# A change to a kernel

A Trainium2 kernel in raw Bass. Each change is traced through the code before it is run; then its result is given, and at the end why.

## The inputs

From the reference program:

~~~python
kernel_name = 'mk_lm_tower_d1_tok_ids1024_r4_73f45f'
~~~

The reference program's inputs, by name, type and shape:

~~~text
x: int32 [1, 2048]
L0_tok_token_table: float32 [12500, 128]
L0_tok_op_table: float32 [10, 128]
L0_tok_var_table: float32 [10, 128]
L0_tok_const_table: float32 [10, 128]
L0_tok_struct_table: float32 [10, 128]
L0_tok_special_table: float32 [12460, 128]
L0_attn_Wq: float32 [256, 1024]
L0_attn_Wk: float32 [256, 1024]
L0_attn_Wv: float32 [256, 1024]
L0_attn_Wproj: float32 [1024, 256]
L0_attn_q_rms_w: float32 [64]
L0_attn_k_rms_w: float32 [64]
L0_attn_omega: float32 [16]
L0_attn_u: float32 [16, 64]
L0_ffn_cn_w1: float32 [256, 256]
L0_ffn_cn_b1: float32 [256]
L0_ffn_cn_w2: float32 [256, 128]
L0_ffn_cn_b2: float32 [128]
L0_ffn_cn_w3: float32 [128, 64]
L0_ffn_cn_b3: float32 [64]
L0_ffn_cn_w4: float32 [64, 1]
L0_ffn_cn_b4: float32 [1]
L0_ffn_gc_w1: float32 [256, 128]
L0_ffn_gc_b1: float32 [128]
L0_ffn_gc_w2: float32 [128, 64]
L0_ffn_gc_b2: float32 [64]
L0_ffn_gc_w3: float32 [64, 1]
L0_ffn_gc_b3: float32 [1]
L0_ffn_adaptive_range: float32 [1]
~~~

## The kernel

This version passes the check below. Parts that the changes do not touch are left out, as marked.

~~~python
import concourse.bass as bass
from concourse import mybir
from contextlib import ExitStack
F32 = mybir.dt.float32
F32R = mybir.dt.float32r
F16 = mybir.dt.float16
BF16 = mybir.dt.bfloat16
I32 = mybir.dt.int32
U32 = mybir.dt.uint32
ALU = mybir.AluOpType
ACT = mybir.ActivationFunctionType
AX = mybir.AxisListType
T = 2048
HALF = 128
C = 256
H = 16
D = 64
P = 128
NT = T // P
NP = H // 2
BLK = 512
NB = T // BLK
TPB = BLK // P
# ... lines 24 to 32 left out
NC = 5
MAX_ROW = P - 1
S_RING, MX_RING, P_RING = 3, 2, 10
WST = 4
def at_least(eng, sem, value):
    if isinstance(value, int) and value <= 0:
        return
    eng.wait_ge(sem, value)
def block_tiles(b):
    return TPB * (b + 1)
BIAS_AT = [sum(block_tiles(x) for x in range(b)) for b in range(NB)]
STEPS = [(b, j) for b in range(NB) for j in range(block_tiles(b))]
NSTEP = len(STEPS)
MAXES = [(b, q, hd, ch) for b in range(NB) for q in range(TPB) for hd in range(2) for ch in range(b + 1)]
NMAX = len(MAXES)
MAX_END = [sum(m[0] <= b for m in MAXES) for b in range(NB)]
LEAD = NMAX - 2 * (NSTEP // 2)
def tower(nc, x, tok_table, op_table, var_table, const_table, struct_table, special_table,
# ... lines 51 to 55 left out
    with ctx:
# ... lines 57 to 67 left out
        ident16 = sb("ident16", [P, P], F16)
        identb = sb("identb", [P, P], BF16)
        mask_s = sb("mask_s", [P, P], BF16)
# ... lines 71 to 76 left out
        A1 = sb("A1", [P, 2, 2, T], F16)
        B1 = sb("B1", [P, 2, T], F16)
        BM = sb("BM", [P, 2, T], F16)
# ... lines 80 to 99 left out
        XN = sb("XN", [P, 2, C], F32, pre)
# ... lines 101 to 128 left out
        OT = sb("OT", [P, NP, T], F32)
        att = ExitStack()
        A2 = sb("A2", [P, 2, T], F16, att)
        B2 = sb("B2", [P, 2, T], F16, att)
        V = sb("V", [P, NT, P], F32, att)
        PB = sb("PB", [P, P_RING, BLK], F32, att)
        acc = sb("acc", [P, 2, 2, BLK], F32, att)
        lnr = sb("lnr", [P, BLK], F32, att)
        R = sb("R", [P, BLK], F32, att)
# ... lines 138 to 140 left out
        nm = sb("nm", [P, 2, 2, TPB], F16, att)
        mrow = sb("mrow", [2 * 2 * TPB, P], F16, att)
        ones = sb("ones", [P, D], F32, att)
        att.close()
        TT = sb("TT", [P, 2, T], F32)
# ... lines 146 to 174 left out
        def bank(n):
            return PS[:, n, :]
        QB, KB, VB = PS[:, 0:2, :], PS[:, 2:4, :], PS[:, 4:6, :]
        TA, TB = 6, 7
# ... lines 179 to 201 left out
        ld_a1 = [sem("ld_a1_0"), sem("ld_a1_1")]
        ld_bm = [sem(f"ld_bm_{c}") for c in range(NB)]
        ld_a2 = [sem(f"ld_a2_{c}") for c in range(NB)]
        ld_b = [sem(f"ld_b_{c}") for c in range(NB)]
        ld_v = [sem(f"ld_v_{c}") for c in range(NB)]
        s_done, exp_done, pv_done = sem("s_done"), sem("exp_done"), sem("pv_done")
        sums = [sem("sums_a"), sem("sums_b")]
        mx_done, mx_read = sem("mx_done"), sem("mx_read")
        nm_ready, mrow_in = sem("nm_ready"), sem("mrow_in")
        misc_done, misc_read = sem("misc_done"), sem("misc_read")
        r_ready, o_done = sem("r_ready"), sem("o_done")
# ... lines 213 to 229 left out
        def tiles(eng, step, per_chain=None, chain=None):
# ... lines 231 to 236 left out
            with eng.Fori(1, NT // 2 - 1) as n:
                if chain is not None:
                    chain.base = (n - 1) * (2 * per_chain) + base
                step(n * 2, 0, n)
                step(n * 2 + 1, 1, n)
            if chain is not None:
                assert chain.n == 2 * per_chain, chain.n
                chain.base, chain.n = base + (NT - 4) * per_chain, 0
            for t in range(NT - 2, NT):
# ... lines 246 to 251 stand in the diff
            return bank(5 + b % 2)
        MISC = 7
        PER_BODY = 2 * NSTEP
        T_AT = {4: (2,), 20: (3,), 32: (0, 1)}
        BLOCK_END = [BIAS_AT[b] + block_tiles(b) for b in range(NB)]
        MISC_USES = []
# ... lines 258 to 281 stand in the diff
            b, qt, hd, c = MAXES[m]
            return b, qt, hd, c, (P * (qt + 1) if c == b else BLK)
        block = ctx.enter_context(nc.Block())
        def add_up(e, eng, iv, k, hd):
            par, s_ = divmod(k, NSTEP)
            b, j = STEPS[s_]
            c0 = P * max(j - TPB * b, 0)
            done = iv * PER_BODY + k
            src = PB[:, (2 * k + hd) % P_RING, c0:]
# ... lines 291 to 299 stand in the diff
                eng.tensor_tensor(dst, dst, src, ALU.add).then_inc(sums[hd], 1)
        NCONST = 3 + 2 + H + NB
        @block.sync
        def _(sp_):
            e = sp_
            e.dma_start(ids[:, :], x.rearrange("o (t p) -> p (o t)", p=P), allow_slow_non_contiguous=True).then_inc(ld_ids, 16)
            for i, (tab, s) in enumerate(((op_table, ld_small), (var_table, ld_small2), (const_table, ld_small3), (struct_table, ld_small4))):
# ... lines 307 to 309 left out
            for dst, src in ((qwb, q_w), (kwb, k_w), (GL[:, NT, :], omega)):
                n = src.shape[0]
                dst = dst[:, :] if dst is qwb or dst is kwb else dst
                e.dma_start(dst, src.rearrange("(o n) -> o n", o=1).broadcast_to([P, n])).then_inc(ld_u, 16)
            n = 0
            for m, w in enumerate((wq, wk, wv)):
# ... lines 316 to 321 left out
            def store(t, r, n):
                at_least(e, v_copied, t + 1)
                e.dma_start(v_d[bass.ds(t * P, P), :], VS[:, r, :]).then_inc(v_stored[r], 16)
                if r == 0 and not (isinstance(t, int) and t == 0):
                    stage(n - 1)
            def stage(n):
                e.wait_ge(stq_filled, n * 4 + 4)
                e.dma_start(qT_d[:, :, bass.ds(n * (2 * P), 2 * P)].rearrange("h r t -> r h t"), STQ[:, :, :]).then_inc(q_stored, 16)
                e.wait_ge(stk_filled, n * 4 + 4)
                e.dma_start(kT_d[:, :, bass.ds(n * (2 * P), 2 * P)].rearrange("h r t -> r h t"), STK[:, :, :]).then_inc(k_stored, 16)
# ... lines 332 to 353 left out
            def chunk(c):
                return slice(BLK * c, BLK * (c + 1))
            def load_a1(q, r):
                e.dma_start(A1[0:D, r, :, :], kT_d[bass.ds(q * 2, 2), 0:D, :].rearrange("h r t -> r h t")).then_inc(ld_a1[r], 16)
                e.dma_start(A1[D:D + NC, r, :, :], c_d.rearrange("(h k) t -> k h t", k=NC)[:, bass.ds(q * 2, 2), :]).then_inc(ld_a1[r], 16)
            def high_queries(dst, q, c, s):
                e.dma_start(dst[0:D, :, chunk(c)], qT_d[bass.ds(q * 2, 2), D:P, chunk(c)].rearrange("h r t -> r h t")).then_inc(s, 16)
            def load_b(q, c):
                high_queries(B1, q, c, ld_b[c])
                e.dma_start(B2[:, :, chunk(c)], qT_d[bass.ds(q * 2, 2), :, chunk(c)].rearrange("h r t -> r h t")).then_inc(ld_b[c], 16)
            def load_kv(q, c):
                e.dma_start(A2[:, :, chunk(c)], kT_d[bass.ds(q * 2, 2), :, chunk(c)].rearrange("h r t -> r h t")).then_inc(ld_a2[c], 16)
                e.dma_start(V[:, TPB * c:TPB * (c + 1), :],
                            v_d[chunk(c), bass.ds(q * P, P)].rearrange("(j p) n -> p j n", p=P)).then_inc(ld_v[c], 16)
            def load_rows(blocks, count):
                e.wait_ge(misc_read, count)
                for i, b in enumerate(blocks):
                    for hd in range(2):
                        at = 2 * TPB * i + TPB * hd
                        e.dma_start(B1[MAX_ROW:MAX_ROW + 1, hd, chunk(b)], mrow[at:at + TPB, :]).then_inc(mrow_in, 16)
            load_a1(0, 0)
            for c in range(NB):
                high_queries(BM, 0, c, ld_bm[c])
# ... lines 377 to 415 stand in the diff
                e.dma_start(dbg[0], OT[:, :, :]).then_inc(fin, 16)
                e.wait_ge(fin, 16)
                return
            e.wait_ge(ffz, 5)
            loads = [(w1[:, :, :], cn_w1.rearrange("(a p) n -> p a n", p=P)), (w2[:, :, :], cn_w2.rearrange("(a p) n -> p a n", p=P)),
                     (w3[:, 0:D], cn_w3), (w4c[0:D, :], cn_w4), (gw1[:, :, :], gc_w1.rearrange("(a p) n -> p a n", p=P)),
                     (gw2[:, 0:D], gc_w2), (gw3c[0:D, :], gc_w3)]
            for i, (b_, n) in enumerate(((cn_b1[0:P], P), (cn_b1[P:C], P), (cn_b2, P), (cn_b3, D), (cn_b4, 0), (gc_b1, P), (gc_b2, D), (gc_b3, 0), (ada, 0))):
                src = b_.rearrange("(p o) -> p o", o=1) if n else b_.rearrange("(o n) -> o n", o=1).broadcast_to([P, 1])
                loads.append((bias[0:(n or P), i:i + 1], src))
            assert len(loads) == FF_LOADS
            for dst, src in loads:
                e.dma_start(dst, src).then_inc(ld_ff, 16)
            for b in range(NB):
                e.wait_ge(out_sum, 2 * (b + 1))
                e.dma_start(out[BLK * b:BLK * (b + 1), :].rearrange("(t p) c -> p t c", p=P), E[:, TPB * b:TPB * (b + 1), :]).then_inc(out_stored, 16)
            e.wait_ge(out_stored, 16 * NB)
        @block.gpsimd
        def _(e):
# ... lines 435 to 440 left out
            def idx(a, t):
                return bass.IndirectOffsetOnAxis(ap=a[:, t:t + 1].bitcast(U32), axis=0)
# ... lines 443 to 461 left out
            g.tensor_copy(ident16[:, :], ident[:, :]).then_inc(consts, 1)
            g.tensor_copy(identb[:, :], ident[:, :]).then_inc(consts, 1)
# ... lines 464 to 467 left out
            ch.inc(g.memset(mask_s[:, :], 0.0))
            ch.inc(g.memset(mask_m[:, :], 0.0))
            ch.wait(e)
            g.affine_select(out=mask_s[:, :], in_=mask_s[:, :], compare_op=ALU.is_ge, fill=NEG,
# ... lines 472 to 476 left out
            for b in range(NB):
                n = block_tiles(b)
                g.iota(off_i[:, BIAS_AT[b]:BIAS_AT[b] + n], pattern=[[P, n]], base=-BLK * b, channel_multiplier=1).then_inc(consts, 1)
            def set_rows(count, what):
                what().then_inc(rows_set, 1)
                e.wait_ge(rows_set, count + 1)
            def ramp(dst, pattern):
# ... lines 484 to 498 stand in the diff
                if t + 4 < NT:
                    gather(t + 4)
                e.wait_ge(kn_ready, t + 1)
                at_least(e, k_low, t)
                g.tensor_tensor(KW[:, :, :], KN[:, :, :],
                                wqk[:, :].rearrange("p (o d) -> p o d", o=1).broadcast_to([P, H, D]), ALU.mult).then_inc(kw_ready, 1)
                if t + 4 < NT:
                    gather_small(t + 4)
                e.wait_ge(k_high, t + 1)
                g.tensor_tensor(KT[:, r, :, D:P], KW[:, :, :], KT[:, r, :, 0:D], ALU.subtract).then_inc(k_low, 1)
                if t in rows:
                    e.wait_ge(k_low, t + 1)
                    set_rows(*rows[t])
# ... lines 512 to 520 stand in the diff
            for z in (w3, w4, gw2, gw3, bias):
                g.memset(z[:, :], 0.0).then_inc(ffz, 1)
            g.memset(sgn[:, :], 1.0).then_inc(ffz, 1)
            e.wait_ge(ffz, 6)
            g.memset(sgn[D:P, :], -1.0).then_inc(ffz, 1)
            def update(n, b):
                e.wait_ge(dw_ready, n + 1)
                sl = slice(BLK * b, BLK * (b + 1))
                g.tensor_tensor(TT[:, 1, sl], TT[:, 1, sl], dw[:, :], ALU.subtract).then_inc(t1_new, 1)
            with e.Fori(0, CYCLES) as cyc:
# ... lines 531 to 533 left out
        def _(e):
            a = nc.scalar
            for n in range(6):
                e.wait_ge(ld_w[n], 16)
                a.activation(wh[:, n % 2, n // 2, :], wst[:, n % WST, :], ACT.Copy).then_inc(wh_ready, 1)
                if n == 1:
# ... lines 540 to 544 left out
                    a.activation(XH[:, 0, :, :].rearrange("p a n -> p (a n)"), bank(TA)[:, C:2 * C], ACT.Copy).then_inc(xh_ready, 1)
                    e.wait_ge(u_sq, 1)
                    a.activation(un[:, :], un[:, :], ACT.Sqrt).then_inc(u_norm, 1)
            def evac_q(t, r, n, k):
                e.wait_ge(trq_done, t * 2 + k + 1)
                if k == 0 and r == 0:
                    at_least(e, q_stored, n * 16)
                a.activation(STQ[:, 8 * k:8 * k + 8, P * r:P * (r + 1)],
                             bank((TB, TA)[k]).bitcast(F16).rearrange("p (h n) -> p h n", n=P), ACT.Copy).then_inc(stq_filled, 1)
            def keys_high(t, r):
                e.wait_ge(kw_ready, t + 1)
                a.activation(KT[:, r, :, 0:D], KW[:, :, :], ACT.Copy).then_inc(k_high, 1)
            def step(t, r, n):
                first, last = isinstance(t, int) and t == 0, isinstance(t, int) and t == NT - 1
# ... lines 559 to 566 left out
                at_least(e, redk_done, t)
                a.activation(SQ[:, H:, :].rearrange("p h d -> p (h d)"), KB.rearrange("p a n -> p (a n)"), ACT.Square).then_inc(sqk_ready, 1)
                if not last:
                    e.wait_ge(xt_done, t + 2)
                    a.activation(XH[:, 1 - r, :, :].rearrange("p a n -> p (a n)"), bank(TA)[:, C:2 * C], ACT.Copy).then_inc(xh_ready, 1)
                e.wait_ge(redk_done, t + 1)
                a.activation(sr[:, :], ms[:, :], ACT.Sqrt, bias=eps_t[:, 0:1], scale=1.0 / D).then_inc(sr_ready, 1)
                if not first:
# ... lines 575 to 578 left out
                if not first:
                    evac_q(t - 1, 1 - r, n_before, 1)
                e.wait_ge(qn_ready, t + 1)
                a.activation(QT[:, r, :, D:P], QN[:, :, :], ACT.Copy).then_inc(q_high, 1)
                e.wait_ge(v_done, t + 1)
                at_least(e, v_stored[r], n * 16)
                a.activation(VS[:, r, :], VB.rearrange("p a n -> p (a n)"), ACT.Copy).then_inc(v_copied, 1)
# ... lines 586 to 588 left out
            a.activation(na[:, :, :], na[:, :, :], ACT.Exp).then_inc(sp_exp, 1)
            e.wait_ge(sp_exp, 1)
            a.activation(na[:, :, :], na[:, :, :], ACT.Ln, bias=1.0).then_inc(sp_ln, 1)
            keys_high(NT - 1, 1)
            evac_q(NT - 1, 1, NT // 2 - 1, 0)
            evac_q(NT - 1, 1, NT // 2 - 1, 1)
            for k, tb in enumerate((TA, TB)):
                e.wait_ge(ct_done, k + 1)
                a.activation(CT[:, 1024 * k:1024 * (k + 1)], bank(tb)[0:NC * H, :].bitcast(F16), ACT.Copy).then_inc(ct_copied, 1)
            if stop == "B":
# ... lines 599 to 609 stand in the diff
                    q = iv * 2 + par
                    if s_ == 0:
                        a.activation(bts[:, par, :, :], BT[:, bass.ds(q * 2, 2), :], ACT.Copy).then_inc(ac, 1)
                        e.wait_ge(ac, q + 1)
# ... lines 614 to 635 stand in the diff
                for half in range(2):
                    e.wait_ge(x2t_done, t + 1)
                    a.activation(TT[:, half, P * t:P * (t + 1)], bank(2 + t % 2)[:, P * half:P * (half + 1)], ACT.Copy,
                                 accum_out=gm[:, half, t:t + 1]).then_inc(tt_copied, 1)
            for t in range(NT):
                e.wait_ge(bn2_ready, t + 1)
# ... lines 642 to 647 left out
            for i, (f, b_, s) in enumerate(((ACT.Gelu, bias[:, 5:6], 1.0), (ACT.Gelu, bias[:, 6:7], 1.0), (ACT.Tanh, halfb[:, 1:2], 0.5))):
                e.wait_ge(g_mm, i + 1)
                a.activation(gv[:, i:i + 1], bank(5)[:, 0:1], f, bias=b_, scale=s).then_inc(g_act, 1)
            def gelu1(n):
                for half in range(2):
                    e.wait_ge(l_done[0], n * 2 + half + 1)
                    at_least(e, l_done[1], n)
                    a.activation(h1[:, half, :], bank(half), ACT.Gelu, bias=bias[:, half:half + 1]).then_inc(a_done[0], 1)
            def gelu2(n):
                e.wait_ge(l_done[1], n + 1)
                at_least(e, l_done[2], n)
                a.activation(h2[:, :], bank(2), ACT.Gelu, bias=bias[:, 2:3]).then_inc(a_done[1], 1)
            def gelu3(n):
                e.wait_ge(l_done[2], n + 1)
                at_least(e, l_done[3], n)
                a.activation(h3[:, :], bank(3), ACT.Gelu, bias=bias[:, 3:4]).then_inc(a_done[2], 1)
            def tanh(n):
                e.wait_ge(l_done[3], n + 1)
                at_least(e, cp_made, n)
                a.activation(th[:, :], bank(4), ACT.Tanh, bias=halfb[:, 0:1], scale=0.5).then_inc(a_done[3], 1)
# ... lines 668 to 680 left out
        def _(e):
            pe = nc.tensor
            def xt(t_plus, r):
                e.wait_ge(xn_ready, t_plus)
                for half in range(2):
                    last = pe.transpose(bank(TA)[:, C + P * half:C + P * (half + 1)], XN[:, r, P * half:P * (half + 1)], ident[:, :])
                last.then_inc(xt_done, 1)
            def project(dst, m, r, chunks):
                for ck in chunks:
                    k = 0
                    for half in range(2):
                        for xs, ws in ((XH, wh), (XH, wl), (XL, wh)):
                            last = pe.matmul(dst[:, ck, :], xs[:, r, half, :], ws[:, half, m, 512 * ck:512 * (ck + 1)],
# ... lines 694 to 696 left out
            def transposes(src, r, k, done):
                for h in range(8):
                    last = pe.transpose(bank((TB, TA)[k]).bitcast(F16)[:, P * h:P * (h + 1)], src[:, r, 8 * k + h, :], ident16[:, :])
# ... lines 700 to 704 left out
            def keys(t, r):
# ... lines 706 to 710 left out
            def step(t, r, n):
                first, last_t = isinstance(t, int) and t == 0, isinstance(t, int) and t == NT - 1
# ... lines 713 to 726 left out
                for half in range(2):
                    for xs, ws in ((XH, wgh), (XH, wgl), (XL, wgh)):
                        last = pe.matmul(bank(TA)[:, 0:H], xs[:, r, half, :], ws[:, half, :], start=k == 0, stop=k == 5)
                        k += 1
                last.then_inc(g_done, 1)
# ... lines 732 to 737 left out
                at_least(e, v_copied, t)
                project(VB, 2, r, (0,))
                if not first:
# ... lines 741 to 745 left out
                if not first:
                    keys(t - 1, 1 - r)
# ... lines 748 to 753 left out
            keys(NT - 1, 1)
            e.wait_ge(cp_ready, 2)
            for k, tb in enumerate((TA, TB)):
                e.wait_ge(stk_filled, 2 * NT)
                for t in range(8):
                    last = pe.transpose(bank(tb).bitcast(F16)[0:NC * H, P * t:P * (t + 1)],
                                        CP[:, 8 * k + t, :, :].rearrange("p h n -> p (h n)"), ident16[:, :])
                last.then_inc(ct_done, 1)
            if stop == "B":
                return
            def max_unit(m, r):
                b, qt, hd, c, n = max_shape(m)
                dst = mx_bank(m)[:, 0:n]
                q0 = BLK * b + P * qt
                last = pe.matmul(dst, BM[:, hd, q0:q0 + P], A1[:, r, hd, BLK * c:BLK * c + n], start=True, stop=c != b)
                if c == b:
# ... lines 770 to 776 stand in the diff
            for m in range(LEAD):
                if m in BLOCK_STARTS:
                    e.wait_ge(ld_bm[MAXES[m][0]], 16)
# ... lines 780 to 847 stand in the diff
                e.wait_ge(x2_ready, t + 1)
                at_least(e, tt_copied, 2 * t - 2)
                for half in range(2):
                    last = pe.transpose(bank(2 + t % 2)[:, P * half:P * (half + 1)], X2[:, t % 2, P * half:P * (half + 1)], ident[:, :])
                last.then_inc(x2t_done, 1)
            e.wait_ge(ld_wp, 16)
            e.wait_ge(att_over, 1)
            for t in range(NT):
                at_least(e, h_added, t - 1)
                for pair in range(NP):
                    last = pe.matmul(bank(t % 2)[:, 0:C], OT[:, pair, P * t:P * (t + 1)], wp[:, pair, :], start=pair == 0, stop=pair == NP - 1)
                last.then_inc(proj_done, 1)
# ... lines 860 to 865 left out
            for half in range(2):
                last = pe.matmul(bank(5)[:, 0:1], gw1[:, half, :], gmean[:, half:half + 1], start=half == 0, stop=half == 1)
            last.then_inc(g_mm, 1)
            for i, w in enumerate((gw2, gw3)):
                e.wait_ge(g_act, i + 1)
                pe.matmul(bank(5)[:, 0:1], w[:, :], gv[:, i:i + 1], start=True, stop=True).then_inc(g_mm, 1)
            def layer1(n, b):
                if not isinstance(n, int) or n >= NB:
                    e.wait_ge(t0_new, n - (NB - 1))
                    e.wait_ge(t1_new, n - (NB - 1))
                for out_half in range(2):
                    at_least(e, a_done[0], n * 2 - 1 + out_half)
                    for half in range(2):
                        last = pe.matmul(bank(out_half), w1[:, half, P * out_half:P * (out_half + 1)], TT[:, half, BLK * b:BLK * (b + 1)],
                                         start=half == 0, stop=half == 1)
                    last.then_inc(l_done[0], 1)
            def layer2(n, b):
                e.wait_ge(a_done[0], n * 2 + 2)
                at_least(e, a_done[1], n)
                for half in range(2):
                    last = pe.matmul(bank(2), w2[:, half, :], h1[:, half, :], start=half == 0, stop=half == 1)
# ... lines 887 to 895 left out
            def stream_back(b):
                e.wait_ge(t0_new, (CYCLES - 1) * NB + b + 1)
                e.wait_ge(t1_new, (CYCLES - 1) * NB + b + 1)
                for pr in range(2 * b, 2 * b + 2):
                    at_least(e, out_sum, pr - 1)
                    for i in range(2):
                        t = 2 * pr + i
                        for half in range(2):
                            last = pe.transpose(bank(6 + pr % 2)[:, C * i + P * half:C * i + P * (half + 1)], TT[:, half, P * t:P * (t + 1)], ident[:, :])
# ... lines 905 to 921 left out
        def _(e):
# ... lines 923 to 991 left out
            def step(t, r, n):
                first, last = isinstance(t, int) and t == 0, isinstance(t, int) and t == NT - 1
# ... lines 994 to 1040 left out
            ch.inc(v.tensor_tensor(jc[:, :, :], cc[:, :, :], at_j[:, :].rearrange("p (t o) -> p t o", o=1).broadcast_to([P, NT, H]), ALU.mult))
            for whole, k, end in ((rest, 0, False), (rest, 1, False), (rest, 2, True), (jc, 3, False), (jc, 4, True)):
                ch.wait(e)
                if end:
# ... lines 1045 to 1050 left out
            for b in range(NB):
                n, o = block_tiles(b), BIAS_AT[b]
                v.tensor_tensor(BT[:, :, o:o + n], cc[:, 0:n, :].rearrange("p t h -> p h t"),
                                off[:, o:o + n].rearrange("p (o n) -> p o n", o=1).broadcast_to([P, H, n]), ALU.mult).then_inc(bt_ready, 1)
# ... lines 1055 to 1059 left out
            v.memset(ones[:, :], 1.0).then_inc(o_done, 2)
            def max_read(m, r, count):
                b, qt, hd, c, n = max_shape(m)
                e.wait_ge(mx_done, count)
                v.tensor_reduce(mxp[:, r, b, 2 * qt + hd, c:c + 1], mx_bank(m)[:, 0:n], AX.X, ALU.max).then_inc(mx_read, 1)
            def negate(r, blocks, reads, links):
                e.wait_ge(mx_read, reads)
                for i, b in enumerate(blocks):
                    v.tensor_reduce(nmf[:, i, :, :].rearrange("p t h -> p (t h)"), mxp[:, r, b, :, 0:b + 1], AX.X, ALU.max).then_inc(dv, 1)
                e.wait_ge(dv, links)
                for i in range(len(blocks)):
                    ins = v.tensor_scalar(nm[:, i, :, :].rearrange("p h t -> p t h"), nmf[:, i, :, :], -0.125, None, ALU.mult)
                ins.then_inc(nm_ready, 1)
            for m in range(LEAD):
# ... lines 1074 to 1101 stand in the diff
            def norm2(t):
                e.wait_ge(ln2_sqrt, t + 1)
                fd.inc(v.reciprocal(lrb[:, t % 2, :], lsb[:, t % 2, :]))
                fd.wait(e)
                at_least(e, x2t_done, t - 1)
                v.tensor_scalar(X2[:, t % 2, :], E[:, t, :], mvb[:, t % 2, 0:1], lrb[:, t % 2, :], ALU.subtract, ALU.mult).then_inc(x2_ready, 1)
            for t in range(NT):
                e.wait_ge(proj_done, t + 1)
                v.tensor_tensor(E[:, t, :], bank(t % 2)[:, 0:C], E[:, t, :], ALU.add).then_inc(h_added, 1)
# ... lines 1111 to 1119 left out
            for dst, src in ((w4, w4c), (gw3, gw3c)):
                v.tensor_copy(dst[0:D, :], src[0:D, :].broadcast_to([D, P])).then_inc(ff_set, 1)
            v.tensor_scalar(halfb[:, 0:1], bias[:, 4:5], 0.5, None, ALU.mult).then_inc(ff_set, 1)
            v.tensor_scalar(halfb[:, 1:2], bias[:, 7:8], 0.5, None, ALU.mult).then_inc(ff_set, 1)
# ... lines 1124 to 1126 left out
            v.tensor_scalar(gmean[:, :], gmean[:, :], 1.0 / T, None, ALU.mult).then_inc(gmean_ready, 1)
            fd.inc(v.tensor_scalar(cpl[:, 0:1], bias[:, 8:9], sgn[:, 0:1], 0.3, ALU.mult, ALU.mult))
            e.wait_ge(g_act, 3)
            fd.inc(v.tensor_scalar(gv[:, 3:4], gv[:, 2:3], bias[:, 8:9], 0.7, ALU.mult, ALU.mult))
            fd.wait(e)
            fd.inc(v.tensor_scalar(cpl[:, 1:2], gv[:, 3:4], 0.1, sgn[:, 0:1], ALU.add, ALU.mult))
            fd.wait(e)
            def update(n, b):
# ... lines 1135 to 1137 left out
                v.tensor_scalar(cp[:, :], th[:, :], cpl[:, 0:1], cpl[:, 1:2], ALU.mult, ALU.add).then_inc(cp_made, 1)
# ... lines 1139 to 1161 left out
def kernel(**inputs):
# ... lines 1163 to 1168 left out
    for name in _INS:
        a = _np.ascontiguousarray(inputs[name])
        arrays[f"in_{name}_dram"] = a
        args.append(nc.dram_tensor(f"in_{name}_dram", a.shape, _mybir.dt.from_np(a.dtype), kind="ExternalInput").ap())
    args.append(nc.dram_tensor("out_0_dram", (T, C), F32, kind="ExternalOutput").ap())
# ... lines 1174 to 1176 left out
~~~

## The check

Each version is built for the chip and then run in the instruction-level simulator with its race detector on. The run must end, and the outputs must be finite and agree with the reference within bounds. A version can fail by a data race, a semaphore race, a deadlock, NaN or inf, wrong values, a read of memory that it has not written, or a refusal by the build. The simulator fills memory that was never written with NaN and refuses most reads of bytes that still belong to an earlier tile.

## Change 1, to the kernel above

~~~diff
--- before.py
+++ after.py
@@ -246,6 +246,8 @@
                 step(t, t % 2, t // 2)
         def s_bank(unit):
             return bank(unit % S_RING)
+        def bank_before(unit):
+            return next(u for u in range(unit - 1, -2 * PER_BODY, -1) if u % (2 * PER_BODY) % S_RING == unit % S_RING)
         def mx_bank(m):
             return bank(3 + m % MX_RING)
         def o_bank(b):
@@ -258,24 +260,41 @@
         for k in range(PER_BODY):
             par, s_ = divmod(k, NSTEP)
             for b in range(NB):
-                if (BLOCK_END[b] + 3) == s_:
+                if BLOCK_END[b] + 3 == s_:
                     MISC_USES.append((k, "sums", par, b))
-            if s_ == 3 and par == 1:
-                MISC_USES.append((k, "sums", 0, NB - 1))
+            if s_ == 3:
+                MISC_USES.append((k, "sums", par - 1, NB - 1))
             if s_ - 1 in T_AT:
                 MISC_USES.append((k, "row", par, T_AT[s_ - 1]))
-        MISC_USES.append((PER_BODY, "sums", 1, NB - 1))
         NMISC = len(MISC_USES)
-        def misc_at(k):
-            return [(i, *use[1:]) for i, use in enumerate(MISC_USES) if use[0] == k]
+        LAST = NP // 2 - 1
+        def misc_at(iv, k):
+            out = []
+            for i, (at, kind, par, what) in enumerate(MISC_USES):
+                before_all = isinstance(iv, int) and iv == 0 and par < 0
+                no_next = isinstance(iv, int) and iv == LAST and kind == "row" and what == (0, 1) and par == 1
+                if at == k and not before_all and not no_next:
+                    out.append((i, kind, par, what))
+            return out
         def row_index(par, blocks):
             return next(i for i, use in enumerate(MISC_USES) if use[1:] == ("row", par, blocks))
-        def sums_index(par, b):
-            return next(i for i, use in enumerate(MISC_USES) if use[1:] == ("sums", par, b))
-        def max_units(k):
+        def sums_done(iv, par, b):
+            if par < 0 and b < NB - 1:
+                return iv * NMISC + (next(i for i, use in enumerate(MISC_USES) if use[1:] == ("sums", 1, b)) - NMISC + 2)
+            return iv * NMISC + (next(i for i, use in enumerate(MISC_USES) if use[1:] == ("sums", par, b)) + 2)
+        FIRST = P_RING // 2
+        def bodies(e, steps):
+            steps(0, 0, FIRST)
+            with e.Fori(0, LAST) as iv:
+                steps(iv, FIRST, PER_BODY)
+                steps(iv + 1, 0, FIRST)
+            steps(LAST, FIRST, PER_BODY)
+        def max_units(iv, k):
             par, s_ = divmod(k, NSTEP)
             for j in range(2):
                 m = LEAD + 2 * s_ + j
+                if isinstance(iv, int) and iv == LAST and par + m // NMAX > 1:
+                    return
                 yield NMAX * par + m, (par + m // NMAX) % 2, m % NMAX
         BLOCK_STARTS = [0] + MAX_END[:-1]
         def max_shape(m):
@@ -291,9 +310,8 @@
             dst = acc[:, b % 2, hd, c0:]
             e.wait_ge(exp_done, done * 2 + hd + 1)
             if j == 0:
-                if (par, b) not in ((0, 0), (0, 1)):
-                    two_ago = (par, b - 2) if b >= 2 else (par - 1, b + 2)
-                    e.wait_ge(misc_done, iv * NMISC + sums_index(*two_ago) + 2)
+                if not (isinstance(iv, int) and iv == 0 and par == 0 and b < 2):
+                    e.wait_ge(misc_done, sums_done(iv, par, b - 2) if b >= 2 else sums_done(iv, par - 1, b + 2))
                 eng.tensor_tensor(dst, src, ones[:, 0:1].broadcast_to([P, BLK]), ALU.mult).then_inc(sums[hd], 1)
             else:
                 e.wait_ge(sums[hd], done)
@@ -377,39 +395,37 @@
             for c in range(NB):
                 load_b(0, c)
                 load_kv(0, c)
-            load_rows((0, 1), 1)
-            with e.Fori(0, NP // 2) as iv:
-                for par in range(2):
-                    q = iv * 2 + par
-                    nxt = iv * 2 + 1 if par == 0 else (iv * 2 + 2) % NP
+            load_rows((0, 1), 2)
+            def pair_loads(iv, par):
+                q = iv * 2 + par
+                more = not (isinstance(iv, int) and par == 1)
+                nxt = q + 1
+                if more:
                     e.wait_ge(pv_done, q * NSTEP + 1)
                     load_a1(nxt, 1 - par)
                     for c in (0, 1):
                         high_queries(BM, nxt, c, ld_bm[c])
-                    for b in range(NB - 1):
+                for b in range(NB - 1):
+                    if more:
                         e.wait_ge(s_done, q * (2 * NSTEP) + 2 * BLOCK_END[b])
                         load_b(nxt, b)
-                        if b == 0:
-                            load_rows((2,), iv * NMISC + row_index(par, (2,)) + 2)
-                            e.wait_ge(mx_done, q * NMAX + MAX_END[2])
-                            high_queries(BM, nxt, 2, ld_bm[2])
-                        if b == 1:
-                            load_rows((3,), iv * NMISC + row_index(par, (3,)) + 2)
-                            e.wait_ge(mx_done, q * NMAX + MAX_END[3])
-                            high_queries(BM, nxt, 3, ld_bm[3])
+                    if b < 2:
+                        load_rows((b + 2,), iv * NMISC + row_index(par, (b + 2,)) + 2)
+                        if more:
+                            e.wait_ge(mx_done, q * NMAX + MAX_END[b + 2])
+                            high_queries(BM, nxt, b + 2, ld_bm[b + 2])
+                if more:
                     for c in range(NB):
                         e.wait_ge(pv_done, q * NSTEP + BIAS_AT[NB - 1] + TPB * (c + 1))
                         load_kv(nxt, c)
                         if c == 1:
                             load_rows((0, 1), iv * NMISC + row_index(par, (0, 1)) + 2)
                     load_b(nxt, NB - 1)
-            for r in range(2):
-                e.wait_ge(ld_a1[r], 32 * (NP // 2 + 1 - r))
-            for c in range(NB):
-                for s in (ld_a2[c], ld_bm[c], ld_v[c]):
-                    e.wait_ge(s, 16 * (NP + 1))
-                e.wait_ge(ld_b[c], 32 * (NP + 1))
-            e.wait_ge(mrow_in, 64 + 128 * NP)
+            with e.Fori(0, LAST) as iv:
+                pair_loads(iv, 0)
+                pair_loads(iv, 1)
+            pair_loads(LAST, 0)
+            pair_loads(LAST, 1)
             e.wait_ge(o_done, 2 + NB * NP)
             e.nop().then_inc(att_over, 1)
             if stop == "C":
@@ -484,15 +500,15 @@
                 return g.iota(dst, pattern=pattern, base=0, channel_multiplier=0, allow_small_or_imprecise_dtypes=True)
             e.wait_ge(consts, NCONST)
             set_rows(0, lambda: g.memset(A1[96:P, :, :, :], 8.0))
-            set_rows(1, lambda: g.memset(A1[D:MAX_ROW, :, :, :], 0.0))
-            set_rows(2, lambda: g.memset(B1[D:P, :, :], 0.0))
             rows = {
-                1: (3, lambda: g.memset(BM[D:P, :, :], 0.0)),
-                2: (4, lambda: ramp(B1[D:D + 3, 0, :], [[0, NB], [1, BLK]])),
-                3: (5, lambda: ramp(B1[D:D + 3, 1, :], [[0, NB], [1, BLK]])),
-                4: (6, lambda: g.memset(BM[D:D + NC, :, :], 64.0)),
-                5: (7, lambda: ramp(BM[D:D + 3, 0, :], [[1, T]])),
-                6: (8, lambda: ramp(BM[D:D + 3, 1, :], [[1, T]])),
+                1: (1, lambda: g.memset(B1[D:P, :, :], 0.0)),
+                2: (2, lambda: g.memset(BM[D:P, :, :], 0.0)),
+                3: (3, lambda: ramp(B1[D:D + 3, 0, :], [[0, NB], [1, BLK]])),
+                4: (4, lambda: ramp(B1[D:D + 3, 1, :], [[0, NB], [1, BLK]])),
+                5: (5, lambda: g.memset(BM[D:D + NC, :, :], 64.0)),
+                6: (6, lambda: ramp(BM[D:D + 3, 0, :], [[1, T]])),
+                7: (7, lambda: ramp(BM[D:D + 3, 1, :], [[1, T]])),
+                12: (8, lambda: g.memset(A1[D:MAX_ROW, :, :, :], 0.0)),
             }
             for t in range(NT):
                 r = t % 2
@@ -512,9 +528,10 @@
             if stop == "B":
                 return
             e.wait_ge(o_done, 2)
-            with e.Fori(0, NP // 2) as iv:
-                for k in range(PER_BODY):
+            def steps(iv, first, end):
+                for k in range(first, end):
                     add_up(e, g, iv, k, 1)
+            bodies(e, steps)
             if stop == "C":
                 return
             e.wait_ge(att_over, 1)
@@ -599,11 +616,22 @@
                 return
             def row(n, count):
                 e.wait_ge(misc_done, count)
-                a.activation(mrow[0:n, :], bank(MISC)[0:n, 0:P // 2].bitcast(F16), ACT.Copy).then_inc(misc_read, 1)
+                return a.activation(mrow[0:n, :], bank(MISC)[0:n, 0:P // 2].bitcast(F16), ACT.Copy)
             e.wait_ge(bt_ready, NB)
-            row(2 * 2 * TPB, 1)
-            with e.Fori(0, NP // 2) as iv:
-                for k in range(PER_BODY):
+            row(2 * 2 * TPB, 2).then_inc(misc_read, 2)
+            def misc(i, kind, iv, upar, what):
+                if kind == "row":
+                    before = {(2,): 64, (3,): 96, (0, 1): 128}[what]
+                    e.wait_ge(mrow_in, iv * 256 + (128 * upar + before))
+                    row(2 * TPB * len(what), iv * NMISC + (i + 2)).then_inc(misc_read, 1)
+                else:
+                    e.wait_ge(misc_done, iv * NMISC + (i + 2))
+                    a.activation(lnr[:, :], bank(MISC), ACT.Ln).then_inc(misc_read, 1)
+                    e.wait_ge(misc_read, iv * NMISC + (i + 2))
+                    e.wait_ge(o_done, iv * (2 * NB) + (NB * upar + what + 2))
+                    a.activation(R[:, :], lnr[:, :], ACT.Exp, scale=-1.0).then_inc(r_ready, 1)
+            def steps(iv, first, end):
+                for k in range(first, end):
                     par, s_ = divmod(k, NSTEP)
                     b, j = STEPS[s_]
                     c0 = P * max(j - TPB * b, 0)
@@ -614,22 +642,14 @@
                     for hd in range(2):
                         unit = 2 * k + hd
                         e.wait_ge(s_done, iv * (2 * PER_BODY) + unit + 1)
-                        if unit >= P_RING:
-                            e.wait_ge(pv_done, iv * PER_BODY + (unit - P_RING) // 2 + 1)
-                            e.wait_ge(sums[hd], iv * PER_BODY + (unit - P_RING) // 2 + 1)
+                        at_least(e, pv_done, iv * PER_BODY + ((unit - P_RING) // 2 + 1))
+                        at_least(e, sums[hd], iv * PER_BODY + ((unit - P_RING) // 2 + 1))
                         a.activation(PB[:, unit % P_RING, c0:], s_bank(unit)[:, c0:], ACT.Exp,
                                      bias=bts[:, par, hd, s_:s_ + 1], scale=0.125).then_inc(exp_done, 1)
-                    for i, kind, upar, what in misc_at(k) + (misc_at(PER_BODY) if k == PER_BODY - 1 else []):
-                        if kind == "row":
-                            before = {(2,): 64, (3,): 96, (0, 1): 128}[what]
-                            e.wait_ge(mrow_in, iv * 256 + 128 * upar + before)
-                            row(2 * TPB * len(what), iv * NMISC + i + 2)
-                        else:
-                            e.wait_ge(misc_done, iv * NMISC + i + 2)
-                            a.activation(lnr[:, :], bank(MISC), ACT.Ln).then_inc(misc_read, 1)
-                            e.wait_ge(misc_read, iv * NMISC + i + 2)
-                            e.wait_ge(o_done, iv * (2 * NB) + NB * upar + what + 2)
-                            a.activation(R[:, :], lnr[:, :], ACT.Exp, scale=-1.0).then_inc(r_ready, 1)
+                    for i, kind, upar, what in misc_at(iv, k):
+                        misc(i, kind, iv, upar, what)
+            bodies(e, steps)
+            misc(-1, "sums", LAST + 1, -1, NB - 1)
             if stop == "C":
                 return
             def transposed(t):
@@ -770,7 +790,65 @@
                     last = pe.matmul(dst[:, P * qt:], identb[:, :], mask_m[:, :], start=False, stop=True)
                 last.then_inc(mx_done, 1)
             def transpose_rows(n):
-                pe.transpose(bank(MISC)[0:n, 0:P // 2].bitcast(F16), nm[:, 0:n // (2 * TPB), :, :].rearrange("p b h t -> p (b h t)"), ident16[:, :]).then_inc(misc_done, 1)
+                return pe.transpose(bank(MISC)[0:n, 0:P // 2].bitcast(F16), nm[:, 0:n // (2 * TPB), :, :].rearrange("p b h t -> p (b h t)"), ident16[:, :])
+            def pv(iv, k):
+                par, s_ = divmod(k, NSTEP)
+                b, j = STEPS[s_]
+                c0 = P * max(j - TPB * b, 0)
+                q = iv * 2 + par
+                if j == 0:
+                    e.wait_ge(o_done, q * NB + (b + 1))
+                if j >= TPB * b and j % TPB == 0:
+                    e.wait_ge(ld_v[b], q * 16 + 16)
+                e.wait_ge(exp_done, iv * (2 * PER_BODY) + (2 * k + 2))
+                for hd in range(2):
+                    rows = slice(D * hd, D * (hd + 1))
+                    last = pe.matmul(o_bank(b)[rows, c0:], V[:, j, rows], PB[:, (2 * k + hd) % P_RING, c0:],
+                                     start=j == 0, stop=j == block_tiles(b) - 1)
+                last.then_inc(pv_done, 1)
+            def misc(i, kind, iv, upar, what):
+                e.wait_ge(misc_read, iv * NMISC + (i + 1))
+                if kind == "row":
+                    e.wait_ge(nm_ready, iv * 6 + (3 * upar + {(2,): 2, (3,): 3, (0, 1): 4}[what]))
+                    transpose_rows(2 * TPB * len(what)).then_inc(misc_done, 1)
+                else:
+                    for hd in range(2):
+                        e.wait_ge(sums[hd], iv * PER_BODY + (NSTEP * upar + BLOCK_END[what]))
+                        last = pe.matmul(bank(MISC)[D * hd:D * (hd + 1), :], ones[:, :], acc[:, what % 2, hd, :], start=True, stop=True)
+                    last.then_inc(misc_done, 1)
+            def steps(iv, first, end):
+                for k in range(first, end):
+                    par, s_ = divmod(k, NSTEP)
+                    b, j = STEPS[s_]
+                    c0 = P * max(j - TPB * b, 0)
+                    q = iv * 2 + par
+                    if j == 0:
+                        e.wait_ge(ld_b[b], q * 32 + 32)
+                        e.wait_ge(mrow_in, q * 128 + {0: 64, 1: 64, 2: 96, 3: 128}[b])
+                    if j >= TPB * b and j % TPB == 0:
+                        e.wait_ge(ld_a2[b], q * 16 + 16)
+                    units = list(max_units(iv, k))
+                    for hd in range(2):
+                        unit = 2 * k + hd
+                        at_least(e, exp_done, iv * (2 * PER_BODY) + (bank_before(unit) + 1))
+                        dst = s_bank(unit)[:, c0:]
+                        keys, queries = slice(P * j, P * (j + 1)), slice(BLK * b + c0, BLK * (b + 1))
+                        pe.matmul(dst, A1[:, par, hd, keys], B1[:, hd, queries], start=True, stop=False)
+                        if j >= TPB * b:
+                            pe.matmul(dst[:, 0:P], identb[:, :], mask_s[:, :], start=False, stop=False)
+                        pe.matmul(dst, A2[:, hd, keys], B2[:, hd, queries], start=False, stop=True).then_inc(s_done, 1)
+                        if hd < len(units):
+                            at, mpar, m = units[hd]
+                            if m == 0:
+                                e.wait_ge(ld_a1[mpar], iv * 32 + 32 * (2 if par else 1))
+                            if m in BLOCK_STARTS:
+                                e.wait_ge(ld_bm[MAXES[m][0]], iv * 32 + 16 * (at // NMAX) + 16)
+                            e.wait_ge(mx_read, iv * (2 * NMAX) + (at - 1))
+                            max_unit(m, mpar)
+                    if not (isinstance(iv, int) and iv == 0 and k < 2):
+                        pv(iv, k - 2)
+                    for i, kind, upar, what in misc_at(iv, k):
+                        misc(i, kind, iv, upar, what)
             e.wait_ge(consts, NCONST)
             e.wait_ge(ct_copied, 2)
             e.wait_ge(ld_a1[0], 32)
@@ -780,68 +858,11 @@
                 at_least(e, mx_read, m - 1)
                 max_unit(m, 0)
             e.wait_ge(nm_ready, 1)
-            transpose_rows(2 * 2 * TPB)
-            with e.Fori(0, NP // 2) as iv:
-                def pv(k):
-                    par, s_ = divmod(k, NSTEP)
-                    b, j = STEPS[s_]
-                    c0 = P * max(j - TPB * b, 0)
-                    q = iv * 2 + par
-                    if j == 0:
-                        e.wait_ge(o_done, q * NB + b + 1)
-                    if j >= TPB * b and j % TPB == 0:
-                        e.wait_ge(ld_v[b], q * 16 + 16)
-                    e.wait_ge(exp_done, iv * (2 * PER_BODY) + 2 * k + 2)
-                    for hd in range(2):
-                        rows = slice(D * hd, D * (hd + 1))
-                        last = pe.matmul(o_bank(b)[rows, c0:], V[:, j, rows], PB[:, (2 * k + hd) % P_RING, c0:],
-                                         start=j == 0, stop=j == block_tiles(b) - 1)
-                    last.then_inc(pv_done, 1)
-                def misc(k):
-                    for i, kind, upar, what in misc_at(k):
-                        e.wait_ge(misc_read, iv * NMISC + i + 1)
-                        if kind == "row":
-                            e.wait_ge(nm_ready, iv * 6 + 3 * upar + {(2,): 2, (3,): 3, (0, 1): 4}[what])
-                            transpose_rows(2 * TPB * len(what))
-                        else:
-                            for hd in range(2):
-                                e.wait_ge(sums[hd], iv * PER_BODY + NSTEP * upar + BLOCK_END[what])
-                                last = pe.matmul(bank(MISC)[D * hd:D * (hd + 1), :], ones[:, :], acc[:, what % 2, hd, :], start=True, stop=True)
-                            last.then_inc(misc_done, 1)
-                for k in range(PER_BODY):
-                    par, s_ = divmod(k, NSTEP)
-                    b, j = STEPS[s_]
-                    c0 = P * max(j - TPB * b, 0)
-                    q = iv * 2 + par
-                    if j == 0:
-                        e.wait_ge(ld_b[b], q * 32 + 32)
-                        e.wait_ge(mrow_in, q * 128 + {0: 64, 1: 64, 2: 96, 3: 128}[b])
-                    if j >= TPB * b and j % TPB == 0:
-                        e.wait_ge(ld_a2[b], q * 16 + 16)
-                    units = list(max_units(k))
-                    for hd in range(2):
-                        unit = 2 * k + hd
-                        if unit >= S_RING:
-                            e.wait_ge(exp_done, iv * (2 * PER_BODY) + unit - S_RING + 1)
-                        dst = s_bank(unit)[:, c0:]
-                        keys, queries = slice(P * j, P * (j + 1)), slice(BLK * b + c0, BLK * (b + 1))
-                        pe.matmul(dst, A1[:, par, hd, keys], B1[:, hd, queries], start=True, stop=False)
-                        if j >= TPB * b:
-                            pe.matmul(dst[:, 0:P], identb[:, :], mask_s[:, :], start=False, stop=False)
-                        pe.matmul(dst, A2[:, hd, keys], B2[:, hd, queries], start=False, stop=True).then_inc(s_done, 1)
-                        at, mpar, m = units[hd]
-                        if m == 0:
-                            e.wait_ge(ld_a1[mpar], iv * 32 + 32 * (2 if par else 1))
-                        if m in BLOCK_STARTS:
-                            e.wait_ge(ld_bm[MAXES[m][0]], iv * 32 + 16 * (at // NMAX) + 16)
-                        e.wait_ge(mx_read, iv * (2 * NMAX) + at - 1)
-                        max_unit(m, mpar)
-                    if k >= 2:
-                        pv(k - 2)
-                    misc(k)
-                pv(PER_BODY - 2)
-                pv(PER_BODY - 1)
-                misc(PER_BODY)
+            transpose_rows(2 * 2 * TPB).then_inc(misc_done, 2)
+            bodies(e, steps)
+            pv(LAST, PER_BODY - 2)
+            pv(LAST, PER_BODY - 1)
+            misc(-1, "sums", LAST + 1, -1, NB - 1)
             if stop == "C":
                 return
             def stream_transpose(t):
@@ -1074,28 +1095,31 @@
                 max_read(m, 0, m + 1)
             dv0 = ch.base + ch.n
             negate(0, (0, 1), LEAD, dv0 + 2)
-            with e.Fori(0, NP // 2) as iv:
-                def output(upar, b):
-                    q = iv * 2 + upar
-                    e.wait_ge(r_ready, q * NB + b + 1)
-                    v.tensor_tensor(OT[:, bass.ds(q, 1), BLK * b:BLK * (b + 1)].rearrange("p o t -> p (o t)"), o_bank(b), R[:, :], ALU.mult).then_inc(o_done, 1)
-                for k in range(PER_BODY):
+            def output(iv, upar, b):
+                q = iv * 2 + upar
+                e.wait_ge(r_ready, q * NB + (b + 1))
+                v.tensor_tensor(OT[:, bass.ds(q, 1), BLK * b:BLK * (b + 1)].rearrange("p o t -> p (o t)"), o_bank(b), R[:, :], ALU.mult).then_inc(o_done, 1)
+            def steps(iv, first, end):
+                for k in range(first, end):
                     par, s_ = divmod(k, NSTEP)
-                    for at, mpar, m in max_units(k):
-                        max_read(m, mpar, iv * (2 * NMAX) + at + 1)
-                    if s_ in T_AT:
+                    units = list(max_units(iv, k))
+                    for at, mpar, m in units:
+                        max_read(m, mpar, iv * (2 * NMAX) + (at + 1))
+                    if s_ in T_AT and units:
                         blocks = T_AT[s_]
                         r = 1 - par if blocks == (0, 1) else par
                         rows = [i for i, use in enumerate(MISC_USES) if use[1] == "row" and use[0] <= k]
                         e.wait_ge(misc_done, iv * NMISC + (rows[-1] + 2 if rows else 1))
-                        negate(r, blocks, iv * (2 * NMAX) + at + 1, iv * 8 + dv0 + 2 + 4 * par + {4: 1, 20: 2, 32: 4}[s_])
-                    if k >= 1:
+                        negate(r, blocks, iv * (2 * NMAX) + (at + 1), iv * 8 + (dv0 + 2 + 4 * par + {4: 1, 20: 2, 32: 4}[s_]))
+                    if not (isinstance(iv, int) and iv == 0 and k == 0):
                         add_up(e, v, iv, k - 1, 0)
-                    for i, kind, upar, what in misc_at(k - 1):
-                        if kind == "sums":
-                            output(upar, what)
-                add_up(e, v, iv, PER_BODY - 1, 0)
-                output(1, NB - 1)
+                    if k > 0:
+                        for i, kind, upar, what in misc_at(iv, k - 1):
+                            if kind == "sums":
+                                output(iv, upar, what)
+            bodies(e, steps)
+            add_up(e, v, LAST, PER_BODY - 1, 0)
+            output(LAST, 1, NB - 1)
             if stop == "C":
                 return
             fd = Chain(ff_dve)
~~~

### Trace

1. Hunks in order.
 - `bank_before`: finds the previous unit on the same S bank (PSUM 0 to 2).
 - `MISC_USES`, `misc_at(iv, k)`, `sums_done`, `bodies`, `max_units(iv, k)`: the "sums" of block 3 moves from the body's end to k = 3 of the next. The last body drops max units and one row.
 - `add_up`: new condition and count on `misc_done`.
 - SP: `load_rows((0, 1), 2)`, and `pair_loads` without the wrapped prefetch or its trailing waits.
 - GpSimd set-up: order of memsets on A1, B1, BM; attention loop through `bodies`.
 - ACT: first `misc_read` increment is 2; `misc` handler; `at_least` on `pv_done` and `sums`.
 - PE: `pv`, `misc`, `steps` hoisted; first `misc_done` increment is 2; `pv(iv, k - 2)` crosses bodies.
 - DVE: `output` and `steps` through `bodies`; `if s_ in T_AT and units`.

2. Constants. `block_tiles` gives 4, 8, 12, 16, so NSTEP = 40, PER_BODY = 80, BLOCK_END = [4, 12, 24, 40]. MAXES has 8 + 16 + 24 + 32 = 80 entries, MAX_END = [8, 24, 48, 80], LEAD = 80 - 40 = 40. NP = 8, so LAST = 3 and FIRST = 5. MISC_USES by k: 0: k3 sums(-1,3); 1: k5 row(0,(2,)); 2: k7 sums(0,0); 3: k15 sums(0,1); 4: k21 row(0,(3,)); 5: k27 sums(0,2); 6: k33 row(0,(0,1)); 7: k43 sums(0,3); 8: k45 row(1,(2,)); 9: k47; 10: k55; 11: k61 row(1,(3,)); 12: k67 sums(1,2); 13: k73 row(1,(0,1)). NMISC = 14.

3. Does the `misc_done` and `misc_read` numbering hold across the skipped first use? The lead transpose gives `misc_done` 2 and its evacuation `misc_read` 2. Body 0 begins at i = 1: PE waits `misc_read` >= 2, then `misc_done` is 3 = i + 2. Body 1, i = 0: PE waits 15, which i = 13 of body 0 gave, and `misc_done` becomes 16. In body 3, i = 13 is dropped, so i = 12 leaves 56; the tail waits for `misc_read` 4*14 + 0 = 56 and ACT for `misc_done` 57. The numbers agree.

4. Is S bank reuse right at the seam? Unit 0 of a later body: u = -1 maps to 159, 159 % 3 = 0, so the wait is `iv*160 + 0`. Unit 1: u = -3 maps to 157, bank 1, wait `iv*160 - 2`. Unit 2: u = -2, bank 2, wait `iv*160 - 1`. For the integer iv = 0 `at_least` skips these. From k = 5 on, with a register iv of 0, every constant is positive.

5. PB ring at the seam: ACT's unit 0 waits for `pv_done` iv*80 - 4, while unit 10 (k = 5) waits for iv*80 + 1. 160 is a multiple of 10, so slots continue. `pv(iv, -2)` reads slots (-4) % 10 = 6 and 7, those of units 156 and 157, with STEPS[38] and exp_done iv*160 - 2. That closes on `e.wait_ge(exp_done, iv * (2 * PER_BODY) + (2 * k + 2))`.

6. acc reuse. DVE handles k = 4 (b = 1, j = 0) at its k = 5, already inside Fori, so the integer exemption does not apply. `sums_done(iv, -1, 3)` gives iv*14 + 2: 2 in body 0, met by the lead transpose; 16 in body 1, met by use 0. For b = 0, `sums_done(iv, -1, 2)` gives iv*14 + 0: 14 in body 1, which use 12 brought. Add-up of k = -1 waits for exp_done (iv*80 - 1)*2 + hd + 1 and reads slot 8 or 9. Sound.

7. o_bank and R. `output(iv, -1, 3)` in body 1 has q = 1, waits `r_ready` 8, and ACT's `o_done` wait is 8 - 4 + 3 + 2 = 9 = 2 + 7 outputs. PE's pv(4) at k = 6 needs that output, done by DVE at k = 4. No cycle there.

8. SP at the seam: could PE wait for a load that waits for pv(78) or pv(79)? PE's k = 0 needs ld_b[0], mrow_in 64 and ld_a2[0]. SP issues these after `pv_done` thresholds of at most 32 within the pair, before the c = 3 wait for 40, and pv(39) of the pair comes at PE's k = 1. No cycle. PE's pv thresholds up to 38 are reached at k = 0.

9. GpSimd set-up: the A1 zero memset moves to t = 12, still after the 8.0 memset (rows_set chain), and nine increments remain. Whether other buffers or `load_a1` care depends on left-out lines; nothing printed speaks against it.

10. Now the last body's max units. `if isinstance(iv, int) and iv == LAST and par + m // NMAX > 1: return`. With par = 1, s_ = 19: m = 78, 79, both yielded, completing pair 7's maxima. At s_ = 20: m = 80, 80 // 80 = 1, 1 + 1 > 1, so nothing is yielded and `units` is empty. On PE `if hd < len(units)` copes.

11. What happens to the negations gated by `if s_ in T_AT and units:` on DVE? T_AT keys are 4, 20, 32. The unwanted one is s_ = 32, blocks (0, 1) of a pair that does not exist. But s_ = 20, blocks (3,), has `r = par` and belongs to the current pair. At k = 60 of iv = 3, `units == []` by step 10, so `negate` for block 3 of pair 7 is skipped as well. Is the matching row also dropped? `no_next` requires `what == (0, 1)`, so use 11, row(1, (3,)) at k = 61, stays.

12. Counts on `nm_ready`: 1 from the lead negate; bodies 0 to 2 add 6 each, giving 19; body 3 par 0 adds 3, giving 22; par 1 at s_ = 4 (m = 48, 49, units present) gives 23. The next increment would come from s_ = 20 and never happens; s_ = 32 is skipped too. PE at k = 61: `e.wait_ge(nm_ready, iv * 6 + (3 * upar + {... (3,): 3 ...}[what]))` = 18 + 3 + 3 = 24. 23 < 24 for ever.

13. Does anything else raise `nm_ready`? Only `ins.then_inc(nm_ready, 1)` in `negate` among the printed lines. PE stops, so `misc_done` stays at 3*14 + 12 = 54; ACT's row waits for 55, and SP's `load_rows((3,), ...)` waits for misc_read 55. DVE and GpSimd then run out of exponentials. Every engine waits.

14. Weighing: the seam counters, rings and banks of steps 3 to 8 are consistent, and no race or wrong value shows before body 3. The stall of steps 11 and 12 is independent of schedule, since it compares an attainable total of 23 with a demanded 24. The forecast is a deadlock in the last pair, PE held on `nm_ready` before the transpose for block 3's maxima.

Verdict before the run: it deadlocks (chance of passing: 3 in 100).

### Result

The version deadlocked.

~~~text
DeadlockException: Deadlock detected!
simulate(): machine quiescent with 20 timeline(s) still parked — deadlock:
  The program has branches, so an instruction said to be still to come may never run.
  Core 0: PE is stuck at I-12246 (Matmult, kernel.py:793): nm_ready (Sem193) is 23 and must be >= 24. Everything found on this core that adds to it has run; DVE I-16438 (TensorScalarPtr, kernel.py:1092) is the last in program order.
  Core 0: SP is stuck at I-983 (DMACopy, kernel.py:391): misc_read (Sem196) is 54 and must be >= 55. ACT I-6512 (Activation, kernel.py:6
~~~

## Trying a fix

Steps 11 and 12 found this fault. The message has PE at kernel.py:793 with nm_ready 23 of 24, SP with misc_read 54 of 55, and DVE's last addition at 1092; it is cut inside the SP entry. Block 3 must be negated with empty units; only the (0, 1) negation may be skipped.

~~~diff
--- before.py
+++ after.py
@@ -1106,5 +1106,5 @@
                     for at, mpar, m in units:
                         max_read(m, mpar, iv * (2 * NMAX) + (at + 1))
-                    if s_ in T_AT and units:
+                    if s_ in T_AT and (units or T_AT[s_] != (0, 1)):
                         blocks = T_AT[s_]
                         r = 1 - par if blocks == (0, 1) else par
~~~

At k = 60 the name at still holds 159 from k = 59, so negate waits for mx_read 3*160 + 160 = 640, which the last maximum gives, and nm_ready reaches 24. The dv count of 3*8 + dv0 + 8 fits the single link added, and misc_done 52 follows the previous row. At s_ = 32 the negation stays skipped, as its row is. The tail counts agree at misc_read 56 and o_done 33. The remaining risk is a fault that the stall hid in left-out lines after attention. Chance of passing: 88 in 100.

The patched version passed the check.

The pass confirms that the negation of block 3 supplies the missing count and that nothing hidden behind the stall fails the check; the patched version was not run on a chip. It cures the fault, adds no excess order and gives up no part of the change. It relies on `at` keeping its value from k = 59. No other printed place needs mending. No run tested the moved memsets or the trimmed SP loads alone.

## Why change 1 failed

A skip must follow the work that is dropped, here the negation of blocks (0, 1) for a pair that does not exist, and not whether the step still has maxima to read. The rule comes from the code and the message. Before the change `max_units` always yielded two units, wrapping to a further pair, and the gate was `s_ in T_AT` alone. The Trainium skill's page on debugging hangs lists an unsatisfiable semaphore wait among the causes, so a chip would hang too (not run).

The trace in hindsight. Steps 10 to 12 decided it and hold. Recounted: `MISC_USES` has 14 entries, the tail demands 56 and 57, and the bank waits at the seam are 0, -2 and -1 relative to `iv*160`. Step 9 rested on left-out lines for the moved A1 memset. The patched version keeps that order and the seam counters and passes, which settles both for the simulator only. The trace named no second fault, and the run shows none.

To carry over. When a loop's last trip is trimmed and a consumer is gated on "this step has work", list each gated action there and check whether it belongs to the dropped work or to the current pair, then total its semaphore against the waits kept on the other engines.
